# A change to a kernel

A Trainium2 kernel in Tile for eight cores. Each change is traced through the code before it is run; then its result is given, and at the end why.

## The inputs

From the reference program:

~~~python
kernel_name = 'mk_conv_preact_d2_conv_nhwc128_6dbc7b'
~~~

The reference program's inputs, by name, type and shape, before any split over the cores:

~~~text
x: bfloat16 [1, 256, 256, 128]
L0_conv_mask: bfloat16 [1, 256, 256]
L0_conv_gamma: bfloat16 [128]
L0_conv_beta: bfloat16 [128]
L0_conv_Wq: bfloat16 [128, 256]
L0_conv_Wk: bfloat16 [128, 256]
L0_conv_Wv: bfloat16 [128, 256]
L0_conv_Wb: bfloat16 [128, 4]
L0_conv_Wu: bfloat16 [128, 256]
L0_conv_bu: bfloat16 [256]
L0_conv_Wo: bfloat16 [256, 128]
L0_conv_bo: bfloat16 [128]
L1_conv_w_in: bfloat16 [512, 128]
L1_conv_conv_w: bfloat16 [256, 1, 3, 3]
L1_conv_conv_b: bfloat16 [256]
L1_conv_x_proj_w: bfloat16 [4, 40, 256]
L1_conv_dt_w: bfloat16 [4, 256, 8]
L1_conv_dt_b: bfloat16 [4, 256]
L1_conv_A_logs: bfloat16 [1024, 16]
L1_conv_Ds: bfloat16 [1024]
L1_conv_ln_w: bfloat16 [256]
L1_conv_ln_b: bfloat16 [256]
L1_conv_w_out: bfloat16 [128, 256]
~~~

## The kernel

This version passes the check below. Parts that the changes do not touch are left out, as marked.

~~~python
import numpy as np
import concourse.bass as bass
from concourse import mybir
from concourse.kernels.custom_comms import mesh
bf = mybir.dt.bfloat16
f32 = mybir.dt.float32
i32 = mybir.dt.int32
OP = mybir.AluOpType
AF = mybir.ActivationFunctionType
AX = mybir.AxisListType
GROUPS = [list(range(8))]
PSUM = bass.MemoryType.PSUM
DRAM = bass.MemoryType.DRAM
def input_shard_spec():
    k8 = ("core_a", "core_b", "hbm")
    k4 = ("core_a", "core_b")
    return {
        "x": (None, k8, None, None),
        "L1_conv_x_proj_w": (k4, None, None),
        "L1_conv_dt_w": (k4, "hbm", None),
        "L1_conv_dt_b": (k4, "hbm"),
        "L1_conv_A_logs": (k8, None),
        "L1_conv_Ds": (k8,),
    }
def tile_plan():
# ... lines 26 to 31 left out
    tiles = [[] for _ in range(8)]
    for n, (a, b, turned) in enumerate(quads):
        t0 = (a, 15 - b) if turned else (a, b)
        A, B = t0
        tiles[n % 8] += [(A, B), (B, A), (15 - B, 15 - A), (15 - A, 15 - B)]
# ... lines 37 to 39 left out
def seen_as(j, k):
    if j < 28:
        gray = (0, 1, 3, 2)
        return (j // 4) * 4 + gray[gray[j % 4] ^ k]
    if j < 30:
        return 28 + ((j - 28) ^ (k >> 1))
    return 30 + ((j - 30) ^ ((k & 1) ^ (k >> 1)))
def kernel(tc, ins, outs):
# ... lines 48 to 52 left out
    tiles = tile_plan()
# ... lines 54 to 71 left out
    xg = nc.dram_tensor("xg", [128, 256, 2, 128], bf)
    pb_all = nc.dram_tensor("pb_all", [8, 4, 8192], bf)
    ys = [nc.dram_tensor(f"ys{g}", [128, 8, 2048], bf) for g in range(4)]
    yr = [nc.dram_tensor(f"yr{g}", [128, 8, 2048], bf) for g in range(2)]
    xod = nc.dram_tensor("xod", [128, 4, 2048], bf)
    dg = [nc.dram_tensor(f"dg{i}", [4, 32 * 8208], bf) for i in range(2)]
    x_in = ins["x"]
    W = {n[3:] if n.startswith("L0_") else n[8:]: a for n, a in ins.items() if n != "x"}
    V, S, P, T = nc.vector, nc.scalar, nc.gpsimd, nc.tensor
    with tc.tile_pool(name="const", bufs=1) as cp, tc.tile_pool(name="l1c", bufs=1) as kp:
        identf = cp.tile([128, 128], f32, name="identf")
        nc.sync.dma_start(identf[:], eye_d[:, :])
        ident = cp.tile([128, 128], bf, name="ident")
        V.tensor_copy(ident[:], identf[:])
        grp = cp.tile([128, 128], f32, name="grp")
        nc.sync.dma_start(grp[:], grp_d[:, :])
        mhalf = cp.tile([128, 64], f32, name="mhalf")
        V.memset(mhalf[:], -0.5)
        ones = cp.tile([128, 128], bf, name="ones")
        V.memset(ones[:], 1.0)
        onesf = cp.tile([128, 128], f32, name="onesf")
        V.memset(onesf[:], 1.0)
        ones256 = cp.tile([128, 128], bf, name="ones256")
        V.memset(ones256[:], 1.0 / 256.0)
        epsc = cp.tile([128, 1], f32, name="epsc")
        V.memset(epsc[:], 1e-5)
        r2 = cp.tile([128, 1], f32, name="r2")
        b2 = cp.tile([128, 1], f32, name="b2")
        def group_norm_affine(pool, psum, blocks, rt, bt, eps, tag):
            gram = psum.tile([128, 512], f32, name="gram", tag="gram")
# ... lines 102 to 104 left out
            gsum = psum.tile([128, 512], f32, name="gsum", tag="gsum")
            for i, blk in enumerate(blocks):
                T.matmul(gsum[:, 0:1], blk, ones[:, 0:1], start=(i == 0), stop=(i == n - 1))
            st = pool.tile([128, 2], f32, name="st" + tag)
            dg = pool.tile([128, 128], f32, name="dg" + tag)
# ... lines 110 to 112 left out
            sg = pool.tile([128, 8, 2], f32, name="sg" + tag)
            mesh.tile_mesh_allgather_device(tc, sg[:], st[:], "R p f -> S p R f", replica_groups=GROUPS)
            tot = pool.tile([128, 2], f32, name="tot" + tag)
            V.reduce_sum(tot[:], sg[:].rearrange("p r f -> p f r"), axis=AX.X)
            mps = psum.tile([128, 512], f32, name="mps", tag="gsum")
            T.matmul(mps[:, 0:2], grp[:], tot[:], start=True, stop=True)
            mv = pool.tile([128, 2], f32, name="mv" + tag)
            V.tensor_copy(mv[:], mps[:, 0:2])
            sq = pool.tile([128, 1], f32, name="sq" + tag)
            V.tensor_tensor(sq[:], mv[:, 0:1], mv[:, 0:1], OP.mult)
            va = pool.tile([128, 1], f32, name="va" + tag)
            V.tensor_tensor(va[:], mv[:, 1:2], sq[:], OP.subtract)
            vb = pool.tile([128, 1], f32, name="vb" + tag)
            V.tensor_scalar(vb[:], va[:], 0.0, eps, OP.max, OP.add)
            P.tensor_tensor(rt[:], vb[:], mhalf[:, 0:1], OP.pow)
            V.scalar_tensor_tensor(bt[:], mv[:, 0:1], -1.0, rt[:], OP.mult, OP.mult)
        sel = kp.tile([128, 4, 128], bf, name="sel")
        wc = kp.tile([128, 9, 256], bf, name="wc")
        wx = kp.tile([128, 2, 96], bf, name="wx")
        dtw = kp.tile([8, 128], bf, name="dtw")
        sv = kp.tile([128, 8], f32, name="sv")
        negA = kp.tile([128, 16], f32, name="negA")
        dsd = kp.tile([128, 128], bf, name="dsd")
        wz = kp.tile([128, 256], bf, name="wz")
        wout = kp.tile([128, 2, 128], bf, name="wout")
        lnw = kp.tile([128, 4], f32, name="lnw")
        with tc.tile_pool(name="l0", bufs=1) as lp, tc.tile_pool(name="l0w", bufs=2) as wp:
            xt = lp.tile([128, 64, 128], bf, name="xt")
# ... lines 141 to 145 left out
            wq = lp.tile([128, 256], bf, name="wq")
            wk = lp.tile([128, 256], bf, name="wk")
            wv = lp.tile([128, 256], bf, name="wv")
            wu = lp.tile([128, 256], bf, name="wu")
            wb = lp.tile([128, 4], bf, name="wb")
            wo = lp.tile([128, 2, 128], bf, name="wo")
            for t, n in ((wq, "Wq"), (wk, "Wk"), (wv, "Wv"), (wu, "Wu"), (wb, "Wb")):
                nc.scalar.dma_start(t[:], W["conv_" + n][:, :])
            nc.scalar.dma_start(wo[:], W["conv_Wo"].rearrange("(b p) c -> p b c", p=128))
            V.tensor_scalar(wo[:], wo[:], 0.5, None, OP.mult)
            bo = lp.tile([1, 128], bf, name="bo")
            nc.scalar.dma_start(bo[:], W["conv_bo"].rearrange("(o c) -> o c", o=1))
            small = lp.tile([128, 4], bf, name="small")
# ... lines 159 to 161 left out
            smallf = lp.tile([128, 4], f32, name="smallf")
            V.tensor_copy(smallf[:], small[:])
            hbu = lp.tile([128, 2], f32, name="hbu")
            V.tensor_scalar(hbu[:], smallf[:, 2:4], 0.5, None, OP.mult)
            mfull = lp.tile([128, 2, 256], bf, name="mfull")
            nc.scalar.dma_start(mfull[:], W["conv_mask"][0].rearrange("(b p) v -> p b v", p=128))
            mown = lp.tile([32, 256], bf, name="mown")
# ... lines 169 to 171 left out
            r1 = lp.tile([128, 1], f32, name="r1")
            b1 = lp.tile([128, 1], f32, name="b1")
            xnT = lp.tile([128, 8192], bf, name="xnT")
            bias = lp.tile([128, 2, 4, 256], bf, name="bias")
            mT = lp.tile([128, 32, 2], f32, name="mT")
            x2 = lp.tile([128, 64, 128], bf, name="x2")
            with tc.tile_pool(name="l0pa", bufs=1, space=PSUM) as pa:
                group_norm_affine(lp, pa, [xt[:, i, :] for i in range(64)], r1, b1, 1e-5, "a")
                rb = lp.tile([128, 128], bf, name="rb")
                bb = lp.tile([128, 128], bf, name="bb")
                for src, dst in ((r1, rb), (b1, bb)):
                    rw = wp.tile([128, 128], f32, name="rw")
                    V.tensor_scalar(rw[:], onesf[:], src[:], None, OP.mult)
                    rp = pa.tile([128, 512], f32, name="rp", tag="gsum")
                    T.matmul(rp[:, 0:128], rw[:], identf[:], start=True, stop=True)
                    V.tensor_copy(dst[:], rp[:, 0:128])
                for b in range(2):
                    mp = pa.tile([128, 512], f32, name="mp", tag="gram")
                    T.matmul(mp[:, 0:32], mown[:, 128 * b : 128 * b + 128], ident[0:32, 0:32], start=True, stop=True)
                    V.tensor_copy(mT[:, :, b], mp[:, 0:32])
                st6 = lp.tile([128, 64, 6], f32, name="st6")
                mv = lp.tile([128, 64, 2], f32, name="mv")
                for q in range(8):
                    sl = slice(8 * q, 8 * q + 8)
                    x1 = wp.tile([128, 8, 128], bf, name="x1")
# ... lines 197 to 201 left out
                rs = lp.tile([128, 64], f32, name="rs")
                S.activation(rs[:], mv[:, :, 1], AF.Abs_reciprocal_sqrt, bias=epsc[:])
                nm = lp.tile([128, 64], f32, name="nm")
                V.scalar_tensor_tensor(nm[:], mv[:, :, 0], -1.0, rs[:], OP.mult, OP.mult)
                for q in range(16):
                    xn = wp.tile([128, 4, 128], bf, name="xn", bufs=3)
                    for i in range(4):
                        n = 4 * q + i
                        if i != 3:
                            V.tensor_scalar(xn[:, i, :], x2[:, n, :], rs[:, n : n + 1], nm[:, n : n + 1], OP.mult, OP.add)
                        else:
                            S.activation(
                                xn[:, i, :], x2[:, n, :], AF.Identity, bias=nm[:, n : n + 1], scale=rs[:, n : n + 1]
                            )
                    tp = pa.tile([128, 512], bf, name="tp", tag="tp", bufs=2)
# ... lines 217 to 221 left out
                pbT = lp.tile([4, 8192], bf, name="pbT")
                for q in range(16):
                    pp = pa.tile([4, 512], f32, name="pp", tag="pp", bufs=2)
# ... lines 225 to 229 left out
                with (
                    tc.tile_pool(name="pre", bufs=1) as qp,
                    tc.tile_pool(name="prep", bufs=1, space=PSUM) as pq,
                ):
                    self32 = qp.tile([128, 512], f32, name="self32")
                    nc.sync.dma_start(self32[:], sel_d[bass.ds(kdir, 1), :, :].rearrange("o p f -> (o p) f"))
                    V.tensor_copy(sel[:].rearrange("p a b -> p (a b)"), self32[:])
                    wi = qp.tile([128, 2, 128], bf, name="wi")
                    cwt = qp.tile([128, 2, 9], bf, name="cwt")
                    cbt = qp.tile([128, 2], bf, name="cbt")
                    xpw = qp.tile([40, 2, 128], bf, name="xpw")
# ... lines 241 to 249 left out
                    cwv = qp.tile([128, 4, 18], f32, name="cwv")
# ... lines 251 to 259 left out
                    cws = qp.tile([128, 18], f32, name="cws")
                    nc.sync.dma_start(cws[:], cwv[:, bass.ds(kdir, 1), :].rearrange("p o t -> p (o t)"))
                    V.tensor_copy(sv[:, 0:2], cbt[:])
                    for hf in range(2):
                        for t in range(9):
                            ws = qp.tile([128, 128], bf, name="ws", bufs=2)
                            V.tensor_scalar(ws[:], wi[:, hf, :], cws[:, 9 * hf + t : 9 * hf + t + 1], None, OP.mult)
                            wps = pq.tile([128, 128], bf, name="wps", bufs=2)
                            T.transpose(wps[:], ws[:], ident[:])
                            S.copy(wc[:, t, 128 * hf : 128 * hf + 128], wps[:])
                    V.memset(wx[:], 0.0)
                    for hf in range(2):
                        xps = pq.tile([128, 128], bf, name="wps", bufs=2)
# ... lines 273 to 276 left out
                    dtl = qp.tile([128, 8], bf, name="dtl")
                    nc.sync.dma_start(dtl[:], W["dt_w"][0])
                    dps = pq.tile([128, 128], bf, name="wps", bufs=2)
                    T.transpose(dps[0:8, :], dtl[:], ident[:])
                    V.tensor_copy(dtw[:], dps[0:8, :])
                    sb_ = qp.tile([128, 8], bf, name="sb_")
# ... lines 283 to 287 left out
                    V.tensor_copy(lnw[:], sb_[:, 2:6])
                    V.tensor_scalar(dsd[:], ident[:], sv[:, 3:4], None, OP.mult)
                    al = qp.tile([128, 16], bf, name="al")
                    nc.sync.dma_start(al[:], W["A_logs"][:, :])
                    ea = qp.tile([128, 16], f32, name="ea")
                    S.activation(ea[:], al[:], AF.Exp)
                    V.tensor_scalar(negA[:], ea[:], -1.0, None, OP.mult)
                    wzl = qp.tile([128, 2, 128], bf, name="wzl")
                    nc.sync.dma_start(wzl[:], W["w_in"][256:512, :].rearrange("(h d) c -> d h c", d=128))
                    wol = qp.tile([128, 256], bf, name="wol")
                    nc.sync.dma_start(wol[:], W["w_out"][:, :])
                    for hf in range(2):
                        zps = pq.tile([128, 128], bf, name="wps", bufs=2)
                        T.transpose(zps[:], wzl[:, hf, :], ident[:])
                        V.tensor_copy(wz[:, 128 * hf : 128 * hf + 128], zps[:])
                        ops_ = pq.tile([128, 128], bf, name="wps", bufs=2)
                        T.transpose(ops_[:], wol[:, 128 * hf : 128 * hf + 128], ident[:])
                        V.tensor_copy(wout[:, hf, :], ops_[:])
                pbs = lp.tile([128, 2, 4, 256], bf, name="pbs")
# ... lines 307 to 311 left out
                mb = lp.tile([128, 2, 256], f32, name="mb")
# ... lines 313 to 319 left out
            with (
                tc.tile_pool(name="l0pb", bufs=1, space=PSUM) as pb,
                tc.tile_pool(name="l0q", bufs=4) as rq,
                tc.tile_pool(name="l0r", bufs=3) as rp_,
            ):
                rows, units = {}, {}
                def project(row, kinds):
                    r = rows.setdefault(row, {})
                    xr = xnT[:, 256 * row : 256 * row + 256]
                    for kind, w in kinds:
                        pr = pb.tile([128, 2, 256], f32, name="pr", tag="pr", bufs=2)
                        for b in range(2):
                            if kind == "v":
                                T.matmul(pr[:, b, :], xr[:, 128 * b : 128 * b + 128], w[:], start=True, stop=True)
                            else:
                                T.matmul(pr[:, b, :], w[:, 128 * b : 128 * b + 128], xr, start=True, stop=True)
                        r["p" + kind] = pr
                def settle(row, kinds):
                    r = rows[row]
                    for kind in kinds:
                        pr = r.pop("p" + kind)
                        dst = rq.tile([128, 2, 256], bf, name=kind + "T")
                        r[kind] = dst
                        if kind == "q":
                            V.tensor_scalar(dst[:], pr[:], 0.125, None, OP.mult)
                        elif kind == "u":
                            for b in range(2):
                                S.activation(dst[:, b, :], pr[:, b, :], AF.Tanh, bias=hbu[:, b : b + 1], scale=0.5)
                        elif kind == "k":
                            S.copy(dst[:], pr[:])
                        else:
                            V.tensor_copy(dst[:], pr[:])
                def attend(m):
                    qb, r = m % 2, rows[m // 2]
                    sc = pb.tile([128, 4, 256], f32, name="sc", tag="sc", bufs=2)
# ... lines 355 to 366 left out
                def exps(m):
                    un = units[m]
                    un["ngm"] = rp_.tile([128, 4], f32, name="ngm")
                    V.tensor_reduce(un["ngm"][:], un["sc"][:], axis=AX.X, op=OP.max, negate=True)
                    un["E"] = rp_.tile([128, 4, 256], bf, name="E")
                    un["sm"] = rp_.tile([128, 4], f32, name="sm")
                    for h in range(4):
                        S.activation(
                            un["E"][:, h, :], un["sc"][:, h, :], AF.Exp, bias=un["ngm"][:, h : h + 1],
                            accum_out=un["sm"][:, h : h + 1],
                        )
                def normalise(m):
                    un = units[m]
                    ri = rp_.tile([128, 4], f32, name="ri")
                    V.reciprocal(ri[:], un["sm"][:])
                    un["En"] = rp_.tile([128, 4, 256], bf, name="En")
                    P.tensor_tensor(un["En"][:], un["E"][:], ri[:].unsqueeze(2).to_broadcast([128, 4, 256]), OP.mult)
                def turn(m):
                    un = units[m]
                    un["et"] = pb.tile([128, 8, 128], bf, name="et", tag="et", bufs=1)
                    for h in range(4):
                        for b in range(2):
                            T.transpose(un["et"][:, 2 * h + b, :], un["En"][:, h, 128 * b : 128 * b + 128], ident[:])
                def turned(m):
                    un = units[m]
                    un["ets"] = rp_.tile([128, 8, 128], bf, name="ets")
                    if m % 2 == 0:
                        V.tensor_copy(un["ets"][:], un["et"][:])
                    else:
                        S.copy(un["ets"][:], un["et"][:])
                def values(m):
                    un, r, qb = units[m], rows[m // 2], m % 2
                    ov = pb.tile([128, 2, 128], f32, name="ov", tag="of", bufs=1)
# ... lines 400 to 406 left out
                    un["og"] = rp_.tile([128, 2, 128], bf, name="og")
# ... lines 408 to 410 left out
                def combine(m):
                    og = units.pop(m)["og"]
                    fo = pb.tile([128, 128], f32, name="fo", tag="of", bufs=1)
# ... lines 414 to 426 left out
                ET = mybir.EngineType
                with tc.manual_schedule(engines={ET.DVE, ET.Pool, ET.Activation, ET.PE}):
# ... lines 429 to 433 left out
                    for t in range(-1, 64 + 4):
                        if t == 4:
                            zer = rq.tile([128, 8208], bf, name="zer", bufs=1)
# ... lines 437 to 453 left out
                        if 0 <= t - 2 < 64:
                            turn(t - 2)
                            turned(t - 2)
                        if t % 2 == 1 and (t + 3) // 2 < 32:
                            project((t + 3) // 2, qk)
                        if t % 2 == 0 and (t + 2) // 2 < 32:
                            project((t + 2) // 2, uv)
                        if 0 <= t - 3 < 64:
                            values(t - 3)
            with tc.tile_pool(name="l0pc", bufs=1, space=PSUM) as pc:
                group_norm_affine(lp, pc, [x2[:, i, :] for i in range(64)], r2, b2, 1e-5, "b")
        def exchange(g, dst, part=None):
            sl = slice(0, 2048) if part is None else slice(1024 * part, 1024 * part + 1024)
            mesh.tile_mesh_alltoall_device(tc, dst[:, :, sl], ys[g][:, :, sl], replica_groups=GROUPS)
        scan_phase(tc, nc, dict(
# ... lines 469 to 476 left out
def scan_phase(tc, nc, e):
    V, S, P, T = nc.vector, nc.scalar, nc.gpsimd, nc.tensor
# ... lines 479 to 482 left out
    NCH = 32
    NU = NCH * 32
    ET = mybir.EngineType
    with (
        tc.tile_pool(name="fix", bufs=1) as fx,
        tc.tile_pool(name="ld", bufs=1) as ld,
        tc.tile_pool(name="xcvp", bufs=3) as xp,
        tc.tile_pool(name="chk", bufs=2) as ck,
        tc.tile_pool(name="tmp", bufs=1) as tm,
        tc.tile_pool(name="eap", bufs=6) as ep,
        tc.tile_pool(name="cgp", bufs=5) as gp,
        tc.tile_pool(name="rows", bufs=2, space=DRAM) as dr,
        tc.tile_pool(name="pu", bufs=2, space=PSUM) as pu,
        tc.tile_pool(name="py", bufs=1, space=PSUM) as py,
        tc.tile_pool(name="pc", bufs=1, space=PSUM) as pc,
        tc.tile_pool(name="pp", bufs=1, space=PSUM) as pp,
    ):
        pads = [fx.tile([128, 10, 258], bf, name=f"pad{i}") for i in range(2)]
        for p_ in pads:
            P.memset(p_[:], 0.0)
        hs = [[fx.tile([128, 1028], bf, name=f"h{i}_{j}") for j in range(6)] for i in range(2)]
# ... lines 504 to 509 left out
        def at(step, fn, first=False):
            todo.setdefault(step, ([], []))[0 if first else 1].append(fn)
        tab = fx.tile([1, 96], i32, name="tab")
        nc.sync.dma_start(tab[:], e["own_d"][bass.ds(e["pid"], 1), :])
        def own_tile(j):
            p0 = nc.sync.value_load(tab[0:1, 3 * j : 3 * j + 1], min_val=0, max_val=112)
            s0 = nc.sync.value_load(tab[0:1, 3 * j + 1 : 3 * j + 2], min_val=0, max_val=240)
            b0 = nc.sync.value_load(tab[0:1, 3 * j + 2 : 3 * j + 3], min_val=0, max_val=1)
            jj = j % 8
            nc.sync.dma_start(
                e["xod"][16 * jj : 16 * jj + 16, j // 8].rearrange("h (w c) -> h w c", w=16),
                xg[bass.ds(p0, 16), bass.ds(s0, 16), bass.ds(b0, 1), :].rearrange("w h o c -> h w (o c)"),
            )
        for j in range(32):
            at(100 + 16 * j, lambda j=j: own_tile(j))
        def load_lines(g):
            xr = ld.tile([128, 8, 2, 128], bf, name="xr")
            xc = ld.tile([128, 8, 2, 128], bf, name="xc")
            nc.sync.dma_start(xr[:], xg[:, bass.ds(rev * (248 - 16 * g) + 8 * g, 8), :, :])
            f0, r0 = 8 * g, 248 - 8 * g
            p0 = rev * (r0 % 128 - f0 % 128) + f0 % 128
            bk = rev * (r0 // 128 - f0 // 128) + f0 // 128
            nc.sync.dma_start(
                xc[:], xg[bass.ds(p0, 8), :, bass.ds(bk, 1), :].rearrange("w (hb h) o c -> h w hb (o c)", hb=2)
            )
            lines[g] = (xr, xc)
        def light(step, pe, act):
            hold = {}
            def first():
                hold["t"] = pe()
            at(step, first)
            at(step + 1, lambda: act(hold["t"]), first=True)
        def orient(g, q):
            def pe():
                xr, xc = lines[g]
                if q % 2 and g < 3 and (g != 2 or q < 3):
                    tp = pc.tile([128, 512], f32, name="cps")[:, :].rearrange("p (a b t) -> p a b t", a=2, b=2)
                else:
                    tp = pp.tile([128, 2, 2, 128], f32, name="tp", tag="pp")[:, :, :, :]
# ... lines 549 to 557 left out
            def act(tp):
                pad, prev = pads[g % 2], pads[(g + 1) % 2]
                S.activation(
                    pad[:, 1 + 2 * q : 3 + 2 * q, 1:257], tp.rearrange("p a b t -> p a (b t)"),
                    AF.Identity, bias=b2[:], scale=r2[:],
                )
                if q == 0 and g > 0:
                    S.copy(pad[:, 0, :], prev[:, 8, :])
                    S.copy(prev[:, 9, :], pad[:, 1, :])
                if q == 3 and g == NCH - 1:
                    V.memset(pad[:, 9, :], 0.0)
            return pe, act
        def conv(c, grp, part):
            s, hf = divmod(grp, 2)
            ch = chunks[c]
            if grp == 0 and part == 0:
                ch["xcv"] = xp.tile([128, 2, 2048], bf, name="xcv")
            if part == 0:
                if 32 * c - 69 + 4 * grp < -8:
                    ch["cps"] = pu.tile([128, 2, 512], f32, name="u")[:, 0, :]
                else:
                    ch["cps"] = pc.tile([128, 512], f32, name="cps")[:, :]
# ... lines 580 to 586 left out
        def conv_out(c, grp):
            s, hf = divmod(grp, 2)
            ch = chunks[c]
            S.activation(
                ch["xcv"][:, hf, 512 * s : 512 * s + 512], ch["cps"], AF.Identity, bias=sv[:, hf : hf + 1]
            )
        def silu(c):
            f = chunks[c]["xcv"][:].rearrange("p a b -> p (a b)")
            for q in range(4):
                S.activation(f[:, 1024 * q : 1024 * q + 1024], f[:, 1024 * q : 1024 * q + 1024], AF.Silu)
        def proj(c, s):
            ch = chunks[c]
            def pe():
                if s == 0:
                    ch["rw"] = tm.tile([80, 2048], bf, name="rw")
                xps = pp.tile([128, 512], f32, name="xps", tag="pp")
                for hf in range(2):
                    T.matmul(
                        xps[0:80, :], wx[:, hf, 0:80], ch["xcv"][:, hf, 512 * s : 512 * s + 512],
                        start=(hf == 0), stop=(hf == 1),
                    )
                return xps
            def act(xps):
                S.copy(ch["rw"][:, 512 * s : 512 * s + 512], xps[0:80, :])
                if s == 3:
                    ch["cd"] = dr.tile([16, 2048], bf, name="cd")
                    nc.sync.dma_start(ch["cd"][:], ch["rw"][32:48, :])
            return pe, act
        def tokens_b(c):
            ch = chunks[c]
            def pe():
                bp = pp.tile([128, 512], f32, name="bp", tag="pp")
                for b in range(16):
                    T.matmul(
                        bp[:, 16 * b : 16 * b + 16], ch["rw"][64:80, b::16], ident[64:80, 64:80],
                        start=True, stop=True,
                    )
                return bp
            def act(bp):
                ch["bts"] = ck.tile([128, 16, 16], bf, name="bts")
                S.copy(ch["bts"][:].rearrange("p a b -> p (a b)"), bp[:, 0:256])
                for g in range(4):
                    nc.sync.dma_start(
                        dg[c % 2][g].rearrange("(p x) -> p x", x=8208)[:, 0:8192]
                        .rearrange("p (b x) -> p b x", x=512)[:, :, 0:16],
                        ch["bts"][32 * g : 32 * g + 32],
                    )
            return pe, act
        def delta(c, s):
            ch = chunks[c]
            def pe():
                dps = pp.tile([128, 512], f32, name="dps", tag="pp")
                T.matmul(dps[:], dtw[:], ch["rw"][0:8, 512 * s : 512 * s + 512], start=True, stop=True)
                return dps
            def act(dps):
                if s == 0:
                    ch["dl"] = ck.tile([128, 2048], f32, name="dl")
                S.activation(ch["dl"][:, 512 * s : 512 * s + 512], dps[:], AF.Identity, bias=sv[:, 2:3])
            return pe, act
        def softplus(c):
            dl = chunks[c]["dl"]
            for q in range(2):
                S.activation(dl[:, 1024 * q : 1024 * q + 1024], dl[:, 1024 * q : 1024 * q + 1024], AF.Softplus)
        def delta_x(c, s):
            ch = chunks[c]
            if s == 0:
                ch["dx"] = tm.tile([128, 2048], bf, name="dx")
            sl = slice(512 * s, 512 * s + 512)
            P.tensor_tensor(ch["dx"][:, sl], ch["dl"][:, sl], ch["xcv"][:, 0, sl], OP.mult)
        def turn(c, s):
            ch = chunks[c]
            def pe():
                tq = pp.tile([128, 4, 128], bf, name="tq", tag="pp")
                for b in range(4):
                    T.transpose(
                        tq[:, b, :],
                        ch["dx"][:, 4 * s + b :: 16], ident[:],
                    )
                return tq
            def act(tq):
                if s == 0:
                    ch["dxT"] = ck.tile([128, 16, 128], bf, name="dxT")
                S.copy(ch["dxT"][:, 4 * s : 4 * s + 4, :], tq[:])
            return pe, act
        def diagonals(c):
            ch = chunks[c]
            ch["D"] = ck.tile([128, 16, 32, 16], bf, name="D")
            for g in range(4):
                nc.sync.dma_start(
                    ch["D"][32 * g : 32 * g + 32].rearrange("p b c n -> p (b c n)"),
                    dg[c % 2][g, 0:262144].rearrange("(p x) -> p x", x=8192),
                )
        for c in range(NCH):
            s0 = 32 * c
            at(s0 - 92, lambda c=c: load_lines(c))
            for q in range(4):
                light((-50, -40, -38, -36)[q] if c == 1 else s0 - 82 + 2 * q, *orient(c, q))
                light(s0 - (31, 30, 29, 27)[q], *proj(c, q))
                light(s0 - 24 + q, *delta(c, q))
                at(s0 - (17, 16, 14, 13)[q], lambda c=c, q=q: delta_x(c, q))
                light(s0 - 10 + q, *turn(c, q))
            light(s0 - 26, *tokens_b(c))
            for grp in range(8):
                for part in range(3):
                    at(s0 - 69 + 4 * grp + part, lambda c=c, grp=grp, part=part: conv(c, grp, part))
                at(s0 - 69 + 4 * grp + 3, lambda c=c, grp=grp: conv_out(c, grp), first=True)
            at(-1 if c == 1 else s0 - 37, lambda c=c: silu(c))
            at(s0 - 20, lambda c=c: softplus(c))
            at(s0 - 19, lambda c=c: diagonals(c))
        def fetch(k):
            c, hf, n = k // 32, k // 16 % 2, k % 16
            ch = chunks[c]
            ct = ep.tile([128, 1024], bf, name="ct")
            nc.sync.dma_start(ct[:], ch["cd"][n, 1024 * hf : 1024 * hf + 1024].partition_broadcast(128))
            ea = ep.tile([128, 1024], bf, name="ea")
            S.activation(ea[:], ch["dl"][:, 1024 * hf : 1024 * hf + 1024], AF.Exp, scale=negA[:, n : n + 1])
            units[k] = dict(ct=ct, ea=ea)
        def inputs(k):
            c, hf, n = k // 32, k // 16 % 2, k % 16
            ch = chunks[c]
            u = pu.tile([128, 2, 512], f32, name="u")
            for b in range(16):
                for gg in range(2):
                    g = 2 * hf + gg
                    sl = slice(32 * g, 32 * g + 32)
                    T.matmul(
                        u[:, gg, b::16], ch["dxT"][sl, b, :], ch["D"][sl, b, :, n],
                        start=True, stop=True,
                    )
            units[k]["u"] = u
        def scan(k):
            n = k % 16
            un = units[k]
            par, slot, off = k // 16 % 2, n % 6, 4 - n // 6
            h = hs[par][slot]
            V.tensor_tensor_scan(
                h[:, off : off + 1024], un["ea"][:], un["u"][:].rearrange("p a b -> p (a b)"),
                hs[1 - par][slot][:, off + 1023 : off + 1024], OP.mult, OP.add,
            )
            cg = gp.tile([128, 1024], bf, name="cg")
            P.tensor_tensor(cg[:], h[:, off : off + 1024], un["ct"][:], OP.mult)
            un["cg"] = cg
        acc = {}
        def output(k):
            c, hf, n = k // 32, k // 16 % 2, k % 16
            if n == 0:
                yp = py.tile([128, 1024], f32, name="yp")
                acc["y"] = yp
                for s in range(2):
                    T.matmul(
                        yp[:, 512 * s : 512 * s + 512], dsd[:],
                        chunks[c]["xcv"][:, 0, 1024 * hf + 512 * s : 1024 * hf + 512 * s + 512],
                        start=True, stop=False,
                    )
            yp, cg = acc["y"], units.pop(k)["cg"]
            for s in range(2):
                T.matmul(
                    yp[:, 512 * s : 512 * s + 512], ident[:], cg[:, 512 * s : 512 * s + 512],
                    start=False, stop=(n == 15),
                )
            if n == 15:
                if c % 2 == 0 and hf == 0:
                    acc["yt"] = tm.tile([128, 16, 16, 16], bf, name="yt")
                yt = acc["yt"]
                l0 = 8 * (c % 2) + 4 * hf
                S.copy(
                    yt[:, :, l0 : l0 + 4, :].rearrange("p B l q -> p l B q"),
                    yp[:].rearrange("p (l B q) -> p l B q", l=4, B=16),
                )
                if c % 2 == 1 and hf == 1:
                    for B in range(16):
                        r, j = where[(c // 2, B)]
                        nc.sync.dma_start(
                            ys[j // 8][:, r, 256 * (j % 8) : 256 * (j % 8) + 256], yt[:, B].rearrange("p l q -> p (l q)")
                        )
                    for g in range(2):
                        if e["ready"][g] == c // 2:
                            for part in range(2):
                                at(k + 6 + 8 * part, lambda g=g, part=part: e["exchange"](g, e["yr"][g], part))
        with tc.manual_schedule(engines={ET.DVE, ET.Pool, ET.Activation, ET.PE, ET.SP}):
            for k in range(-92, NU + 5):
                early, late = todo.pop(k, ((), ()))
                for fn in early:
                    fn()
                if 0 <= k + 4 < NU:
                    fetch(k + 4)
                if 0 <= k + 1 < NU:
                    inputs(k + 1)
                if 0 <= k < NU:
                    scan(k)
                if 0 <= k - 4 < NU:
                    output(k - 4)
                for fn in late:
                    fn()
            assert not todo
def final_phase(tc, nc, e):
    V, S, P, T = nc.vector, nc.scalar, nc.gpsimd, nc.tensor
    xod, yr, ident, ones256, epsc = e["xod"], e["yr"], e["ident"], e["ones256"], e["epsc"]
    wz, wout, lnw, r2, b2 = e["wz"], e["wout"], e["lnw"], e["r2"], e["b2"]
    tiles, out = e["tiles"], e["out"]
    with (
        tc.tile_pool(name="fin", bufs=1) as fp,
        tc.tile_pool(name="fyl", bufs=3) as fy,
        tc.tile_pool(name="fw", bufs=2) as fw,
        tc.tile_pool(name="fps", bufs=2, space=PSUM) as ps,
    ):
        xo = fp.tile([128, 4, 16, 128], bf, name="xo")
        nc.sync.dma_start(xo[:].rearrange("p g w c -> p g (w c)"), xod[:, :, :])
        yls = {}
        def load_y(g):
            yls[g] = fy.tile([128, 8, 8, 256], bf, name="yl", tag="big")
            flat = yls[g][:].rearrange("p r j t -> p r (j t)")
            if g < 2:
                nc.sync.dma_start(flat, yr[g][:, :, :])
            else:
                e["exchange"](g, flat)
        for g in range(3):
            load_y(g)
        zs = {}
        fins = {}
        row, col = 16 * 256 * 128, 16 * 128
        def write_out(g, fg):
            n = 0
            for r in range(8):
                for jj in range(0, 8, 2):
                    A, B = tiles[r][8 * g + jj]
                    C, D = tiles[r][8 * g + jj + 1]
                    base = out[0, 16 * A : 16 * A + 16, 16 * B : 16 * B + 16, :]
                    dst = bass.AP(
                        base.tensor, base.offset, [[(C - A) * row + (D - B) * col, 2], [256 * 128, 16], [1, col]]
                    )
                    eng = nc.scalar if g == 3 and n % 2 else nc.sync
                    eng.dma_start(
                        dst, fg[16 * jj : 16 * jj + 32, r, :]
                    )
                    n += 1
        def z_in(i):
            g, w0 = divmod(i, 4)
            tp = ps.tile([128, 512], bf, name="tp", tag="b")
            for w in range(4):
                T.transpose(tp[:, 128 * w : 128 * w + 128], xo[:, g, 4 * w0 + w, :], ident[:])
            xoT = fw.tile([128, 512], bf, name="xoT")
            V.tensor_scalar(xoT[:], tp[:], r2[:], b2[:], OP.mult, OP.add)
            return xoT
        def z_out(i, xoT):
            g, w0 = divmod(i, 4)
            if w0 == 0:
                zs[g] = fw.tile([128, 2, 16, 8, 16], bf, name="zT")
            for hf in range(2):
                zp = ps.tile([128, 512], f32, name="zp", tag="a")
                T.matmul(zp[:], wz[:, 128 * hf : 128 * hf + 128], xoT[:], start=True, stop=True)
                S.activation(
                    zs[g][:, hf, 4 * w0 : 4 * w0 + 4].rearrange("p w j h -> p (w j h)"), zp[:], AF.Silu
                )
        st = [dict() for _ in range(16)]
        yzs = {}
        def sum_directions(t):
            g, jp = divmod(t, 4)
            yl = yls[g]
            yp = ps.tile([128, 2, 2, 256], f32, name="yp", tag="yp")
            for hf in range(2):
                for jt in range(2):
                    j = 2 * t + jt
                    for k in range(4):
                        src = yl[:, 2 * k + hf, seen_as(j, k) - 8 * g, :]
                        if k >= 2:
                            src = src[:, ::-1]
                        if k % 2 == 0:
                            src = src.rearrange("p (l q) -> p q l", l=16)
                        else:
                            src = src.rearrange("p (l q) -> p l q", l=16)
                        T.matmul(
                            yp[:, hf, jt, :].rearrange("p (w h) -> p w h", w=16), ident[:], src,
                            start=(k == 0), stop=(k == 3),
                        )
            ysb = fw.tile([128, 2, 512], bf, name="ysb")
            S.copy(ysb[:], yp[:].rearrange("p f j t -> p f (j t)"))
            st[t]["ysb"] = ysb
            if t == 3:
                load_y(3)
        def centre(t):
            ysb = st[t].pop("ysb")
            mp = ps.tile([128, 512], f32, name="mp", tag="a")
            for hf in range(2):
                T.matmul(mp[:], ones256[:], ysb[:, hf, :], start=(hf == 0), stop=(hf == 1))
            yc = fw.tile([128, 2, 512], bf, name="yc", bufs=3)
            for hf in range(2):
                V.tensor_tensor(yc[:, hf, :], ysb[:, hf, :], mp[:], OP.subtract)
            sq = fw.tile([128, 2, 512], bf, name="sq")
            V.tensor_tensor(sq[:], yc[:], yc[:], OP.mult)
            st[t].update(yc=yc, sq=sq)
        def spread(t):
            sq = st[t].pop("sq")
            vp = ps.tile([128, 512], f32, name="vp", tag="a")
            for hf in range(2):
                T.matmul(vp[:], ones256[:], sq[:, hf, :], start=(hf == 0), stop=(hf == 1))
            rs = fw.tile([128, 512], bf, name="rs")
            S.activation(rs[:], vp[:], AF.Abs_reciprocal_sqrt, bias=epsc[:])
            st[t]["rs"] = rs
        def scale(t):
            yc, rs = st[t].pop("yc"), st[t].pop("rs")
            yn = fw.tile([128, 2, 512], bf, name="yn")
            V.tensor_tensor(yn[:], yc[:], rs[:].unsqueeze(1).to_broadcast([128, 2, 512]), OP.mult)
            ya = fw.tile([128, 2, 512], bf, name="ya")
            for hf in range(2):
                S.activation(
                    ya[:, hf, :], yn[:, hf, :], AF.Identity, bias=lnw[:, 2 + hf : 3 + hf], scale=lnw[:, hf : hf + 1]
                )
            st[t]["ya"] = ya
        def gate(t):
            g, jp = divmod(t, 4)
            if jp == 0:
                yzs[g] = fw.tile([128, 2, 16, 8, 16], bf, name="yz")
            ya = st[t].pop("ya")
            for hf in range(2):
                V.tensor_tensor(
                    yzs[g][:, hf, :, 2 * jp : 2 * jp + 2, :].rearrange("p w j h -> p j w h"),
                    ya[:, hf, :].rearrange("p (j w h) -> p j w h", j=2, w=16),
                    zs[g][:, hf, :, 2 * jp : 2 * jp + 2, :].rearrange("p w j h -> p j w h"), OP.mult,
                )
        def project_out(g, w0):
            if w0 == 0:
                fins[g] = fw.tile([128, 16, 128], bf, name="fin")
            op = ps.tile([128, 4, 128], f32, name="op", tag="b")
            for w in range(4):
                for hf in range(2):
                    T.matmul(
                        op[:, w, :], yzs[g][:, hf, 4 * w0 + w].rearrange("p j h -> p (j h)"), e["wout"][:, hf, :],
                        start=(hf == 0), stop=(hf == 1),
                    )
            V.tensor_tensor(fins[g][:, 4 * w0 : 4 * w0 + 4, :], op[:], xo[:, g, 4 * w0 : 4 * w0 + 4, :], OP.add)
            if w0 == 3:
                fg = fy.tile([128, 8, 2048], bf, name="fg", tag="big")
                mesh.tile_mesh_allgather_device(
                    tc, fg[:], fins[g][:].rearrange("p w c -> p (w c)"), "R p f -> S p R f", replica_groups=GROUPS,
                )
                write_out(g, fg)
        ET = mybir.EngineType
        with tc.manual_schedule(engines={ET.DVE, ET.Pool, ET.PE}):
            def gates(g):
                held = None
                for i in range(4 * g, 4 * g + 5):
                    nxt = z_in(i) if i < 4 * g + 4 else None
                    if held is not None:
                        z_out(i - 1, held)
                    held = nxt
            gates(0)
            for t in range(16 + 5):
                if t < 16:
                    sum_directions(t)
                if 0 <= t - 1 < 16:
                    centre(t - 1)
                if t % 4 == 0 and t >= 8:
                    for w0 in range(4):
                        project_out(t // 4 - 2, w0)
                if 0 <= t - 2 < 16:
                    spread(t - 2)
                if 0 <= t - 3 < 16:
                    scale(t - 3)
                if 0 <= t - 4 < 16:
                    gate(t - 4)
                if t % 4 == 3 and 7 <= t <= 15:
                    gates(t // 4)
~~~

## The check

Each version is built for the chip and then run in the instruction-level simulator with its race detector on. The run must end, and the outputs must be finite and agree with the reference within bounds. A version can fail by a data race, a semaphore race, a deadlock, NaN or inf, wrong values, a read of memory that it has not written, or a refusal by the build. The simulator fills memory that was never written with NaN and refuses most reads of bytes that still belong to an earlier tile. Tile gives a tile its slot at its first write; tiles of one tag take their slots in the order in which the code first writes them, while other ready work may be reordered; a deadlock over slots is found when the kernel is built.

## Change 1, to the kernel above

~~~diff
--- before.py
+++ after.py
@@ -806,7 +806,6 @@
         fins = {}
         row, col = 16 * 256 * 128, 16 * 128
         def write_out(g, fg):
-            n = 0
             for r in range(8):
                 for jj in range(0, 8, 2):
                     A, B = tiles[r][8 * g + jj]
@@ -815,11 +814,10 @@
                     dst = bass.AP(
                         base.tensor, base.offset, [[(C - A) * row + (D - B) * col, 2], [256 * 128, 16], [1, col]]
                     )
-                    eng = nc.scalar if g == 3 and n % 2 else nc.sync
+                    eng = nc.scalar if g == 3 else nc.sync
                     eng.dma_start(
                         dst, fg[16 * jj : 16 * jj + 32, r, :]
                     )
-                    n += 1
         def z_in(i):
             g, w0 = divmod(i, 4)
             tp = ps.tile([128, 512], bf, name="tp", tag="b")
@@ -831,7 +829,7 @@
         def z_out(i, xoT):
             g, w0 = divmod(i, 4)
             if w0 == 0:
-                zs[g] = fw.tile([128, 2, 16, 8, 16], bf, name="zT")
+                zs[g] = fw.tile([128, 2, 16, 8, 16], bf, name="zT", bufs=4)
             for hf in range(2):
                 zp = ps.tile([128, 512], f32, name="zp", tag="a")
                 T.matmul(zp[:], wz[:, 128 * hf : 128 * hf + 128], xoT[:], start=True, stop=True)
@@ -872,7 +870,7 @@
             yc = fw.tile([128, 2, 512], bf, name="yc", bufs=3)
             for hf in range(2):
                 V.tensor_tensor(yc[:, hf, :], ysb[:, hf, :], mp[:], OP.subtract)
-            sq = fw.tile([128, 2, 512], bf, name="sq")
+            sq = fw.tile([128, 2, 512], bf, name="sq", bufs=1)
             V.tensor_tensor(sq[:], yc[:], yc[:], OP.mult)
             st[t].update(yc=yc, sq=sq)
         def spread(t):
@@ -896,7 +894,7 @@
         def gate(t):
             g, jp = divmod(t, 4)
             if jp == 0:
-                yzs[g] = fw.tile([128, 2, 16, 8, 16], bf, name="yz")
+                yzs[g] = fw.tile([128, 2, 16, 8, 16], bf, name="yz", bufs=1)
             ya = st[t].pop("ya")
             for hf in range(2):
                 V.tensor_tensor(
@@ -906,7 +904,7 @@
                 )
         def project_out(g, w0):
             if w0 == 0:
-                fins[g] = fw.tile([128, 16, 128], bf, name="fin")
+                fins[g] = fw.tile([128, 16, 128], bf, name="fin", bufs=1)
             op = ps.tile([128, 4, 128], f32, name="op", tag="b")
             for w in range(4):
                 for hf in range(2):
@@ -923,14 +921,12 @@
                 write_out(g, fg)
         ET = mybir.EngineType
         with tc.manual_schedule(engines={ET.DVE, ET.Pool, ET.PE}):
-            def gates(g):
-                held = None
-                for i in range(4 * g, 4 * g + 5):
-                    nxt = z_in(i) if i < 4 * g + 4 else None
-                    if held is not None:
-                        z_out(i - 1, held)
-                    held = nxt
-            gates(0)
+            held = None
+            for i in range(17):
+                nxt = z_in(i) if i < 16 else None
+                if held is not None:
+                    z_out(i - 1, held)
+                held = nxt
             for t in range(16 + 5):
                 if t < 16:
                     sum_directions(t)
@@ -945,5 +941,3 @@
                     scale(t - 3)
                 if 0 <= t - 4 < 16:
                     gate(t - 4)
-                if t % 4 == 3 and 7 <= t <= 15:
-                    gates(t // 4)
~~~

### Trace

1. The diff, hunk by hunk.
 - `write_out`: the counter `n` goes; for `g == 3` all 32 output DMAs leave on `nc.scalar`, otherwise on `nc.sync`. Source `fg`, destination `out`.
 - `z_out`: tag `zT` (SBUF pool `fw`) goes from 2 slots to 4.
 - `centre`: tag `sq` goes from 2 slots to 1.
 - `gate`: tag `yz` goes from 2 slots to 1.
 - `project_out`: tag `fin` goes from 2 slots to 1.
 - Schedule: `gates(g)` disappears; one loop of 17 trips does all `z_in`/`z_out` before the main loop. It touches `xoT`, `zT` and PSUM tags `a` and `b`.
 - End of the main loop: the calls `gates(t // 4)` at t = 7, 11, 15 go.

2. `write_out`. `r` runs 0..7 and `jj` 0, 2, 4, 6, so 32 DMAs per group, with the same `dst` and `fg[16 * jj : 16 * jj + 32, r, :]` as before. `nc.scalar` already issued half of these for g = 3. The Trainium skill (DMA page) gives plain transfers to SP or ACT and says both run on the same 16 engines. Each DMA covers its own block of `out`, so the issuing queue adds no overlap. This hunk closes, except that the tile placement rests on `tile_plan`, which is partly left out and untouched.

3. Space. `zT` is 2·16·8·16 = 4096 bf16 = 8192 B, so two more slots add 16384 B. `sq` gives back 2048, `yz` 8192 and `fin` 4096, together 14336 B. Net growth is 2048 B per partition. The `final_phase` pools after the change: `xo` 16384, `big` 3·32768 = 98304, and `fw` 69632, in all 184320 B. The printed constants add about 10 KiB. That makes about 190 KiB against the roughly 208 KiB usable according to the Trainium skill (SBUF page). No space fault follows from the printed lines.

4. PSUM. Tag `a` has 2 banks, `b` 2 banks, and `yp` is 2·2·256·4 = 4096 B, two banks, times 2 slots = 4. The sum is 8 banks, unchanged.

5. The gate loop. At i = 0 only `z_in(0)` runs. At i = 1, `z_in(1)` then `z_out(0, held)`. At i = 2, `z_in(2)` writes `xoT` into the slot of `xoT` 0, whose reader `z_out(0)` was issued in the trip before. At i = 16, `nxt` is None and `z_out(15)` runs. Does `zT` ever wait for a slot? Four groups, four slots, no reuse. `z_in` reads `xo`, `r2` and `b2`, all written earlier. The `tp` tiles on tag `b` are evicted by `V.tensor_scalar` in the same trip. This closes, and `zs[0..3]` exist before any `gate`.

6. `yz` with one slot. `yzs[1]` is first written by `gate(4)` at t = 8. Its slot needs the reads of `yzs[0]` by `project_out(0, 0..3)`, which stands earlier in trip t = 8. At t = 12, `project_out(1, ...)` again precedes `gate(8)`; at t = 16, `project_out(2, ...)` precedes `gate(12)`. By itself the write follows its readers in the code.

7. `fin` with one slot. `fins[1]` is first written at t = 12; the reader of `fins[0]`, the allgather, was issued at t = 8 when `w0 == 3`. The add waits for that gather. Nothing the gather needs stands later than t = 8 in the printed code: its `fg` takes the `big` slot of `yl` 1, whose last read is `sum_directions(7)`. This closes too.

8. `sq` with one slot. The main loop orders one trip as `sum_directions(t)`, `centre(t - 1)`, `project_out` (when `t % 4 == 0 and t >= 8`), `spread(t - 2)`. `centre(t - 1)` writes `V.tensor_tensor(sq[:], yc[:], yc[:], OP.mult)`. The former tile, `sq` of t - 2, is read by `T.matmul(vp[:], ones256[:], sq[:, hf, :], ...)` in `spread(t - 2)`, which comes later in that same trip. So the DVE write of `sq(t - 1)` must wait for a PE instruction written after it. The question is whether PE can reach it without DVE.

9. An ordinary trip, t = 2. DVE subtracts into `yc(1)`, then stops at `sq(1)` until `vp(0)` has read `sq(0)`. PE order is `yp(2)`, `mp(1)`, `vp(0)`. `mp(1)` needs `ysb(1)`, a ScalarE copy. `vp(0)` needs a slot of tag `a`: the tiles before it are `mp(0)`, whose DVE subtractions ended in trip 1, and `mp(1)`, in the other slot. PE therefore can reach `vp(0)` if each engine only keeps its own order. Trips 3 to 7 have the same shape, with `vp(t - 3)` evicted by ScalarE.

10. Trip t = 8, the first with `project_out`. `tc.manual_schedule(engines={ET.DVE, ET.Pool, ET.PE})` keeps DVE and PE in written order.
 - DVE: `yc(7)` subtractions, `sq(7)` write, then the four additions `V.tensor_tensor(fins[0][...], op[:], xo[...], OP.add)`, later `scale(5)`.
 - PE: `yp(8)`, `mp(7)`, `op` 0, `op` 1, `op` 2, `op` 3, then `vp(6)`.
 
 `sq(7)` waits for `vp(6)` to read `sq(6)`, the only slot's holder.

11. Tag `b` has 2 slots. The last `tp` tiles are gone, so `op` 0 and `op` 1 get slots. `op` 2 needs the slot of `op` 0, released only by the addition for `w0 = 0` on DVE. That addition stands behind `sq(7)` on DVE. So `sq(7)` waits for `vp(6)`, `vp(6)` stands behind `op` 2 on PE, `op` 2 waits for the addition, and the addition stands behind `sq(7)`. The cycle is closed. ScalarE has no part in it, so its freedom to reorder cannot open it.

12. Cross-check against the former count. With two slots, `sq(7)` took the slot of `sq(5)`, read by `vp(5)` in trip 7, earlier on PE than any `op`. The wait was already satisfiable there; one slot makes it point forward. If the manual order were one global order instead of one per engine, the forward wait would already block at t = 2. Both readings end the same way.

13. Weighing. The gate loop, the larger `zT`, single `yz`, single `fin` and the output queue all close, and space and banks suffice. The single `sq` slot gives a certain cycle between DVE and PE over tags `sq` and `b`, at t = 8 at the latest. A deadlock over slots is found when the kernel is built, before any value is computed. The forecast is a deadlock.

Verdict before the run: it deadlocks (chance of passing: 3 in 100).

### Result

The version deadlocked.

~~~text
concourse.bass_interp.DeadlockException: Deadlock detected!
Tile op_58311 (needed by I-58312, InstMatmult from kernel.py::911) is waiting for a slot of tag 'b' of pool 'fps' (bufs=2); all of that tag's slots are held by op_58291, op_58301.
Tile sq_58288 (needed by I-58289, InstTensorTensor from kernel.py::874) is waiting for a slot of tag 'sq' (without tag= or offset=, a tile's tag is its name) of pool 'fw' (bufs=1); all of that tag's slots are held by sq_58249.
If the tiles on a line above must be live at the same time, raise bufs= for their tag or give some of them another tag.
Core 0, ins I-58300, InstTensorTensor from kernel.py::915 deadlocked waiting for instruction I-58289, InstTensorTensor from kernel.py::874 to start in instruction I-58300
Core 0, ins I-58310, InstTensorTensor from kernel.py::915 deadlocked waiting for instruction I-58300, InstTensorTensor from kernel.py::915 to start in instruction I-58310
Core 0, ins I-58313, InstMatmult from kernel.py::911 deadlocked waiting for instruction I-58312, InstMatmult from kernel.py::911 to start in instruction I-58313
Core 0, ins I-58314, InstMatmult from kernel.py::911 deadlocked waiting for instruction I-58313, InstMatmult from kernel.py::911 to start in instruction I-58314
Core 0, ins I-58317, InstMatmult from kernel.py::911 deadlocked waiting for instr
~~~

## Trying a fix

Steps 8, 10 and 11 found it. sq_58288 is sq(7), held off by sq_58249, sq(6); op_58311 is the third op of trip 8, held off by op_58291 and op_58301. The printed message is cut. PE must read sq(6) before DVE writes sq(7) and before any op.

~~~diff
--- before.py
+++ after.py
@@ -931,4 +931,6 @@
                 if t < 16:
                     sum_directions(t)
+                if 0 <= t - 2 < 16:
+                    spread(t - 2)
                 if 0 <= t - 1 < 16:
                     centre(t - 1)
@@ -936,6 +938,4 @@
                     for w0 in range(4):
                         project_out(t // 4 - 2, w0)
-                if 0 <= t - 2 < 16:
-                    spread(t - 2)
                 if 0 <= t - 3 < 16:
                     scale(t - 3)
~~~

The read of sq(t - 2) by vp(t - 2) now precedes the write of sq(t - 1), so one slot suffices. On tag a, vp(t - 2) takes the slot of vp(t - 3) and mp(t - 1) that of mp(t - 2), both drained without later work. rs(t - 2) follows scale(t - 4) of the former trip. Space stays at the trace's total. The remaining risk is a fault in the collectives that the deadlock hid, which looks small. Chance of passing: 90 in 100.

The patched version passed the check.

The run confirms that the order sum, spread, centre, project frees the single `sq` slot in time; the patched version was not run on a chip. The patch cures the fault and keeps every line of change 1. It gives up `mp(t - 1)` standing ahead of `vp(t - 2)` on PE. "before any op" is too strong: before the third suffices. Placing `spread(t - 2)` between `centre(t - 1)` and `project_out` would also open the cycle.

## Why change 1 failed

A tile's first write waits until the last reader of the slot's former holder is done. If that reader stands later in the code, on another engine, its engine must be able to reach it without anything that stands behind that write on the writer's engine. That follows from slots being given at the first write, with DVE and PE kept in written order.

Before the change, the pool's two slots protected these lines: `sq` of t - 1 took the slot of `sq` t - 3, read in the trip before.

On a chip. The build stops while the instructions are being ordered, so no program exists and nothing reaches a chip.

The trace in hindsight. The forecast was right. Step 11 decided it, and step 10 has the DVE and PE orders behind it.

Step 12 holds as the conditional it is. `sq` 0 is written at t = 1, so `centre(t - 1)` first reuses the slot at t = 2, and one global order would block there; either reading ends in a deadlock. The message tells the two apart: it shows `op` tiles held, which a block at t = 2 could not produce. The result settles that each engine keeps its own order.

Step 3 called its sum on printed lines only; the message raises no space fault, and the patched version passes with the same slot counts, the single `sq` slot among them.

To carry over. When a change cuts the slots of a tag in a manually scheduled software pipeline, check whether the next tile's write precedes the last reader of the old one in the code, and whether anything that must run before that reader waits, through a slot or through data, for work that stands behind the write.
